# Attention phase: finer interleaving of score matmuls, value matmuls and the next quad's maximum tiles in the tensor-engine step loop

A Trainium2 kernel in raw Bass, reviewed for correctness before it was run.

## The reference

~~~python
import numpy as np
import jax
import jax.numpy as jnp
def _softmax(x, axis=-1):
    return jax.nn.softmax(x, axis=axis)
def _gelu(x):
    return jax.nn.gelu(x, approximate=True)
def _silu(x):
    return jax.nn.silu(x)
def _sigmoid(x):
    return jax.nn.sigmoid(x)
def _layernorm(x, axis=-1, eps=1e-05):
    m = jnp.mean(x, axis=axis, keepdims=True)
    v = jnp.var(x, axis=axis, keepdims=True)
    return (x - m) / jnp.sqrt(v + eps)
def _scatter_add(tgt, idx, src, axis=0):
    return tgt.at[idx].add(src)
def _segment_sum(src, seg, n):
    return jax.ops.segment_sum(src, seg, n)
kernel_name = 'mk_cond_seq_d4_seqx_r4_55b397'
def setup_inputs(seed: int=0):
    np.random.seed(seed)
    _w = jnp.asarray
    def _rec_inputs():
        import jax
        import jax.numpy as jnp
        _rk = jax.random.key(seed)
        x = 7.22e-05 + 1 * jax.random.normal(jax.random.fold_in(_rk, 1), (2, 1024, 256), jnp.float32)
        _lenS = 1024 - jax.random.randint(jax.random.fold_in(_rk, 7), (2,), 0, max(1, 1024 // 4) + 1, jnp.int32)
        _lenS2 = 1024 - jax.random.randint(jax.random.fold_in(_rk, 8), (2,), 0, max(1, 1024 // 4) + 1, jnp.int32)
        cond_256 = -0.0209273 + 1.04763 * jax.random.normal(jax.random.fold_in(_rk, 11), (2, 64), jnp.float32)
        return (x, cond_256)
    x, cond_256 = _rec_inputs()
    def _L0_cond_setup():
        import jax, jax.numpy as jnp
        import numpy as np
        from math import sqrt
        D_MODEL = 256
        N_HEADS = 16
        D_T = 64
        D_HID = 4 * D_MODEL
        EPS = 1e-06
        def _rmsnorm(x):
            return x * jax.lax.rsqrt(jnp.mean(x * x, axis=-1, keepdims=True) + EPS)
        def _ada_rmsnorm(x, t, gamma_w, beta_w):
            gamma = (t @ gamma_w.T)[:, None, :]
            beta = (t @ beta_w.T)[:, None, :]
            return gamma * _rmsnorm(x) + beta
        def _attention(x, W_q, W_k, W_v, W_o):
            b, l, dm = x.shape
            d_head = dm // N_HEADS
            scale = sqrt(N_HEADS / dm)
            def split(y):
                return y.reshape(b, l, N_HEADS, d_head).transpose(0, 2, 1, 3)
            q = split(x @ W_q.T)
            k = split(x @ W_k.T)
            v = split(x @ W_v.T)
            attn = jax.nn.softmax(scale * jnp.einsum('bnqd,bnkd->bnqk', q, k), axis=-1)
            o = jnp.einsum('bnqk,bnkd->bnqd', attn, v)
            o = o.transpose(0, 2, 1, 3).reshape(b, l, dm)
            return o @ W_o.T
        def _swiglu(x, gate_w, hidden_w, out_w, out_b):
            return jax.nn.silu(x @ gate_w.T) * (x @ hidden_w.T) @ out_w.T + out_b
        key = jax.random.key(seed)
        ks = jax.random.split(key, 16)
        s = 0.02
        inp = {'x': jax.random.normal(ks[0], (4, 512, D_MODEL), dtype=jnp.float32), 't': jax.random.normal(ks[1], (4, D_T), dtype=jnp.float32), 'attn_gamma_w': jax.random.normal(ks[2], (D_MODEL, D_T), dtype=jnp.float32) * s, 'attn_beta_w': jax.random.normal(ks[3], (D_MODEL, D_T), dtype=jnp.float32) * s, 'W_q': jax.random.normal(ks[4], (D_MODEL, D_MODEL), dtype=jnp.float32) * s, 'W_k': jax.random.normal(ks[5], (D_MODEL, D_MODEL), dtype=jnp.float32) * s, 'W_v': jax.random.normal(ks[6], (D_MODEL, D_MODEL), dtype=jnp.float32) * s, 'W_o': jax.random.normal(ks[7], (D_MODEL, D_MODEL), dtype=jnp.float32) * s, 'attn_alpha_w': jax.random.normal(ks[8], (D_MODEL, D_T), dtype=jnp.float32) * s, 'ffn_gamma_w': jax.random.normal(ks[9], (D_MODEL, D_T), dtype=jnp.float32) * s, 'ffn_beta_w': jax.random.normal(ks[10], (D_MODEL, D_T), dtype=jnp.float32) * s, 'gate_w': jax.random.normal(ks[11], (D_HID, D_MODEL), dtype=jnp.float32) * s, 'hidden_w': jax.random.normal(ks[12], (D_HID, D_MODEL), dtype=jnp.float32) * s, 'out_w': jax.random.normal(ks[13], (D_MODEL, D_HID), dtype=jnp.float32) * s, 'out_b': jnp.zeros((D_MODEL,), dtype=jnp.float32), 'ffn_alpha_w': jax.random.normal(ks[14], (D_MODEL, D_T), dtype=jnp.float32) * s}
        return inp
    _L0_cond_all = _L0_cond_setup()
    _L0_cond_in = {k: v for k, v in _L0_cond_all.items() if k in ('attn_gamma_w', 'attn_beta_w', 'W_q', 'W_k', 'W_v', 'W_o', 'attn_alpha_w', 'ffn_gamma_w', 'ffn_beta_w', 'gate_w', 'hidden_w', 'out_w', 'out_b', 'ffn_alpha_w')}
    del _L0_cond_all
    def _L1_cond_setup():
        import jax, jax.numpy as jnp
        import numpy as np
        EPS = 1e-05
        key = jax.random.key(seed)
        k1, k2, k3, k4 = jax.random.split(key, 4)
        b, t, d, num_con = (8, 1024, 256, 64)
        return {'input': jax.random.normal(k1, (b, t, d), dtype=jnp.float32), 'convInfo': jax.random.normal(k2, (b, num_con), dtype=jnp.float32), 'weight': jnp.ones((d,), dtype=jnp.float32), 'bias': jnp.zeros((d,), dtype=jnp.float32), 'lin_w': jax.random.normal(k3, (d, num_con), dtype=jnp.float32) * (1.0 / np.sqrt(num_con)), 'lin_b': jax.random.normal(k4, (d,), dtype=jnp.float32) * 0.01}
    _L1_cond_all = _L1_cond_setup()
    _L1_cond_in = {k: v for k, v in _L1_cond_all.items() if k in ('weight', 'bias', 'lin_w', 'lin_b')}
    del _L1_cond_all
    def _L2_cond_setup():
        import jax, jax.numpy as jnp
        import numpy as np
        EPS = 1e-06
        def act_quant(x):
            scale = 127.0 / jnp.clip(jnp.max(jnp.abs(x), axis=-1, keepdims=True), 1e-05, None)
            return jnp.clip(jnp.round(x * scale), -128.0, 127.0) / scale
        def weight_quant(w):
            scale = 1.0 / jnp.clip(jnp.mean(jnp.abs(w)), 1e-05, None)
            return jnp.clip(jnp.round(w * scale), -1.0, 1.0) / scale
        key = jax.random.key(seed)
        k0, k1, k2, k3, k4 = jax.random.split(key, 5)
        B, S, D, FF, C = (4, 1024, 256, 1024, 64)
        return {'x': jax.random.normal(k0, (B, S, D), jnp.float32), 'cond': jax.random.normal(k1, (B, C), jnp.float32), 'norm_w': jax.random.normal(k2, (D, C), jnp.float32) * 0.02, 'up_w': jax.random.normal(k3, (2 * FF, D), jnp.float32) * 0.02, 'down_w': jax.random.normal(k4, (D, FF), jnp.float32) * 0.02}
    _L2_cond_all = _L2_cond_setup()
    _L2_cond_in = {k: v for k, v in _L2_cond_all.items() if k in ('norm_w', 'up_w', 'down_w')}
    del _L2_cond_all
    def _L3_cond_setup():
        import jax, jax.numpy as jnp
        import numpy as np
        DIM = 256
        BN = 128
        H = 64
        DELTA_SCALE = 0.1
        key = jax.random.key(seed)
        ks = jax.random.split(key, 10)
        B, L = (16, 512)
        def init(k, shape, fan_in):
            bound = 1.0 / np.sqrt(fan_in)
            return jax.random.uniform(k, shape, jnp.float32, -bound, bound)
        return {'x': jax.random.normal(ks[0], (B, L, DIM), jnp.float32), 'h_lang': jax.random.normal(ks[1], (B, H), jnp.float32), 'Wd': init(ks[2], (BN, DIM), DIM), 'bd': init(ks[3], (BN,), DIM), 'Wu': init(ks[4], (DIM, BN), BN), 'bu': init(ks[5], (DIM,), BN), 'Wdd': init(ks[6], (BN * DIM, H), H), 'bdd': init(ks[7], (BN * DIM,), H), 'Wdu': init(ks[8], (DIM * BN, H), H), 'bdu': init(ks[9], (DIM * BN,), H)}
    _L3_cond_all = _L3_cond_setup()
    _L3_cond_in = {k: v for k, v in _L3_cond_all.items() if k in ('Wd', 'bd', 'Wu', 'bu', 'Wdd', 'bdd', 'Wdu', 'bdu')}
    del _L3_cond_all
    return {'x': x, 'cond_256': cond_256, 'L0_cond_attn_gamma_w': _L0_cond_in['attn_gamma_w'], 'L0_cond_attn_beta_w': _L0_cond_in['attn_beta_w'], 'L0_cond_W_q': _L0_cond_in['W_q'], 'L0_cond_W_k': _L0_cond_in['W_k'], 'L0_cond_W_v': _L0_cond_in['W_v'], 'L0_cond_W_o': _L0_cond_in['W_o'], 'L0_cond_attn_alpha_w': _L0_cond_in['attn_alpha_w'], 'L0_cond_ffn_gamma_w': _L0_cond_in['ffn_gamma_w'], 'L0_cond_ffn_beta_w': _L0_cond_in['ffn_beta_w'], 'L0_cond_gate_w': _L0_cond_in['gate_w'], 'L0_cond_hidden_w': _L0_cond_in['hidden_w'], 'L0_cond_out_w': _L0_cond_in['out_w'], 'L0_cond_out_b': _L0_cond_in['out_b'], 'L0_cond_ffn_alpha_w': _L0_cond_in['ffn_alpha_w'], 'L1_cond_weight': _L1_cond_in['weight'], 'L1_cond_bias': _L1_cond_in['bias'], 'L1_cond_lin_w': _L1_cond_in['lin_w'], 'L1_cond_lin_b': _L1_cond_in['lin_b'], 'L2_cond_norm_w': _L2_cond_in['norm_w'], 'L2_cond_up_w': _L2_cond_in['up_w'], 'L2_cond_down_w': _L2_cond_in['down_w'], 'L3_cond_Wd': _L3_cond_in['Wd'], 'L3_cond_bd': _L3_cond_in['bd'], 'L3_cond_Wu': _L3_cond_in['Wu'], 'L3_cond_bu': _L3_cond_in['bu'], 'L3_cond_Wdd': _L3_cond_in['Wdd'], 'L3_cond_bdd': _L3_cond_in['bdd'], 'L3_cond_Wdu': _L3_cond_in['Wdu'], 'L3_cond_bdu': _L3_cond_in['bdu']}
def reference(x, cond_256, L0_cond_attn_gamma_w, L0_cond_attn_beta_w, L0_cond_W_q, L0_cond_W_k, L0_cond_W_v, L0_cond_W_o, L0_cond_attn_alpha_w, L0_cond_ffn_gamma_w, L0_cond_ffn_beta_w, L0_cond_gate_w, L0_cond_hidden_w, L0_cond_out_w, L0_cond_out_b, L0_cond_ffn_alpha_w, L1_cond_weight, L1_cond_bias, L1_cond_lin_w, L1_cond_lin_b, L2_cond_norm_w, L2_cond_up_w, L2_cond_down_w, L3_cond_Wd, L3_cond_bd, L3_cond_Wu, L3_cond_bu, L3_cond_Wdd, L3_cond_bdd, L3_cond_Wdu, L3_cond_bdu):
    import jax
    import jax.numpy as jnp
    def _L0_cond_ref(x, t, attn_gamma_w, attn_beta_w, W_q, W_k, W_v, W_o, attn_alpha_w, ffn_gamma_w, ffn_beta_w, gate_w, hidden_w, out_w, out_b, ffn_alpha_w):
        import jax, jax.numpy as jnp
        import numpy as np
        from math import sqrt
        D_MODEL = 256
        N_HEADS = 16
        D_T = 64
        D_HID = 4 * D_MODEL
        EPS = 1e-06
        def _rmsnorm(x):
            return x * jax.lax.rsqrt(jnp.mean(x * x, axis=-1, keepdims=True) + EPS)
        def _ada_rmsnorm(x, t, gamma_w, beta_w):
            gamma = (t @ gamma_w.T)[:, None, :]
            beta = (t @ beta_w.T)[:, None, :]
            return gamma * _rmsnorm(x) + beta
        def _attention(x, W_q, W_k, W_v, W_o):
            b, l, dm = x.shape
            d_head = dm // N_HEADS
            scale = sqrt(N_HEADS / dm)
            def split(y):
                return y.reshape(b, l, N_HEADS, d_head).transpose(0, 2, 1, 3)
            q = split(x @ W_q.T)
            k = split(x @ W_k.T)
            v = split(x @ W_v.T)
            attn = jax.nn.softmax(scale * jnp.einsum('bnqd,bnkd->bnqk', q, k), axis=-1)
            o = jnp.einsum('bnqk,bnkd->bnqd', attn, v)
            o = o.transpose(0, 2, 1, 3).reshape(b, l, dm)
            return o @ W_o.T
        def _swiglu(x, gate_w, hidden_w, out_w, out_b):
            return jax.nn.silu(x @ gate_w.T) * (x @ hidden_w.T) @ out_w.T + out_b
        a_alpha = (t @ attn_alpha_w.T)[:, None, :]
        x = x + a_alpha * _attention(_ada_rmsnorm(x, t, attn_gamma_w, attn_beta_w), W_q, W_k, W_v, W_o)
        f_alpha = (t @ ffn_alpha_w.T)[:, None, :]
        return x + f_alpha * _swiglu(_ada_rmsnorm(x, t, ffn_gamma_w, ffn_beta_w), gate_w, hidden_w, out_w, out_b)
    def _L1_cond_ref(input, convInfo, weight, bias, lin_w, lin_b):
        import jax, jax.numpy as jnp
        import numpy as np
        EPS = 1e-05
        mean = jnp.mean(input, axis=-1, keepdims=True)
        var = jnp.mean(jnp.square(input - mean), axis=-1, keepdims=True)
        out = (input - mean) * jax.lax.rsqrt(var + EPS) * weight + bias
        tar_bias = jnp.tanh(convInfo @ lin_w.T + lin_b)[:, None, :]
        out = out + tar_bias
        return out * weight + bias
    def _L2_cond_ref(x, cond, norm_w, up_w, down_w):
        import jax, jax.numpy as jnp
        import numpy as np
        EPS = 1e-06
        def act_quant(x):
            scale = 127.0 / jnp.clip(jnp.max(jnp.abs(x), axis=-1, keepdims=True), 1e-05, None)
            return jnp.clip(jnp.round(x * scale), -128.0, 127.0) / scale
        def weight_quant(w):
            scale = 1.0 / jnp.clip(jnp.mean(jnp.abs(w)), 1e-05, None)
            return jnp.clip(jnp.round(w * scale), -1.0, 1.0) / scale
        scale = cond @ norm_w.T + 1.0
        ms = jnp.mean(x * x, axis=-1, keepdims=True)
        h = x * (scale[:, None, :] * jax.lax.rsqrt(ms + EPS))
        u = h @ up_w.T
        val, gate = jnp.split(u, 2, axis=-1)
        h = val * jax.nn.gelu(gate, approximate=False)
        hq = h + jax.lax.stop_gradient(act_quant(h) - h)
        wq = down_w + jax.lax.stop_gradient(weight_quant(down_w) - down_w)
        y = hq @ wq.T
        return y + x
    def _L3_cond_ref(x, h_lang, Wd, bd, Wu, bu, Wdd, bdd, Wdu, bdu):
        import jax, jax.numpy as jnp
        import numpy as np
        DIM = 256
        BN = 128
        H = 64
        DELTA_SCALE = 0.1
        B, L, D = x.shape
        dWd = ((h_lang @ Wdd.T + bdd) * DELTA_SCALE).reshape(B, BN, D)
        dWu = ((h_lang @ Wdu.T + bdu) * DELTA_SCALE).reshape(B, D, BN)
        Wd_b = Wd + dWd
        Wu_b = Wu + dWu
        down = jax.nn.relu(jnp.einsum('bld,bnd->bln', x, Wd_b) + bd)
        up = jnp.einsum('bln,bdn->bld', down, Wu_b) + bu
        return x + up
    x = _L0_cond_ref(x, cond_256, L0_cond_attn_gamma_w, L0_cond_attn_beta_w, L0_cond_W_q, L0_cond_W_k, L0_cond_W_v, L0_cond_W_o, L0_cond_attn_alpha_w, L0_cond_ffn_gamma_w, L0_cond_ffn_beta_w, L0_cond_gate_w, L0_cond_hidden_w, L0_cond_out_w, L0_cond_out_b, L0_cond_ffn_alpha_w)
    x = _L1_cond_ref(x, cond_256, L1_cond_weight, L1_cond_bias, L1_cond_lin_w, L1_cond_lin_b)
    x = _L2_cond_ref(x, cond_256, L2_cond_norm_w, L2_cond_up_w, L2_cond_down_w)
    x = _L3_cond_ref(x, cond_256, L3_cond_Wd, L3_cond_bd, L3_cond_Wu, L3_cond_bu, L3_cond_Wdd, L3_cond_bdd, L3_cond_Wdu, L3_cond_bdu)
    return x
_drawn_inputs = setup_inputs
def setup_inputs(seed=0):
    import zlib
    import numpy as np
    out = dict(_drawn_inputs(seed))
    spreads = {'L0_cond_out_b': (0.0, 2.0), 'L1_cond_weight': (1.0, 0.2), 'L1_cond_bias': (0.0, 0.1)}
    factors = {'L0_cond_attn_gamma_w': 8.0,
     'L0_cond_attn_beta_w': 8.0,
     'L0_cond_W_q': 8.0,
     'L0_cond_W_k': 8.0,
     'L0_cond_W_v': 8.0,
     'L0_cond_W_o': 8.0,
     'L0_cond_attn_alpha_w': 8.0,
     'L0_cond_ffn_gamma_w': 8.0,
     'L0_cond_ffn_beta_w': 8.0,
     'L0_cond_gate_w': 8.0,
     'L0_cond_hidden_w': 8.0,
     'L0_cond_out_w': 8.0,
     'L0_cond_ffn_alpha_w': 3.934,
     'L1_cond_lin_b': 8.0,
     'L2_cond_norm_w': 8.0,
     'L2_cond_up_w': 3.346,
     'L2_cond_down_w': 3.338,
     'L3_cond_bd': 4.229,
     'L3_cond_bu': 4.323}
    for name, (base, spread) in spreads.items():
        noise = np.random.default_rng([zlib.crc32(name.encode()), seed]).standard_normal(out[name].shape)
        drawn = base * np.exp(spread * noise) if base else spread * noise
        out[name] = jnp.asarray(drawn.astype(out[name].dtype))
    for name, factor in factors.items():
        out[name] = (out[name] * factor).astype(out[name].dtype)
    return out
~~~

## The kernel before

This version passed the check below.

Parts that the change does not touch are left out, as marked.

~~~python
from contextlib import ExitStack
import concourse.bass as bass
from concourse import mybir
F32 = mybir.dt.float32
F32R = mybir.dt.float32r
BF16 = mybir.dt.bfloat16
ALU = mybir.AluOpType
ACT = mybir.ActivationFunctionType
AX = mybir.AxisListType
B, S, D = 2, 1024, 256
T = B * S
P = 128
KD = D // P
CH = 512
NCH = T // CH
HEADS, HD = 16, 16
JH = 4
NQ = HEADS // JH
QUADS = B * NQ
NCOND = 64
HID = 1024
NJ = HID // P
BN = 128
KT = S // P
ROWS = 6 * HD
MROWS = ROWS + 3
SCALE = (HEADS / D) ** 0.5
STEPS = 2 * KT
MAXTILES = JH * KT * 2
RING = 3
UCOLS = (2 * KD * HID + NJ * D) // QUADS
HGROUPS = 16
GW = 4 * CH
MAGIC = 12582912.0
AG, AB, AA, FG, FB, FA, NRM, LIN = range(8)
V_OUTB, V_W, V_B, V_LINB, V_BU, V_BD = range(6)
Q_PARTS, K_PARTS = (0, 1, 2, 0, 1, 0), (0, 0, 0, 1, 1, 2)
# ... lines 38 to 74 left out
def build(nc, x_in, cond_in, condw_in, vecs_in, w1_in, wo_in, ffn_in, up_in, down_in,
          hyp_in, wd_in, bdd_in, wu_in, bdu_in, ident_in, out):
    ctx = ExitStack()
    with ctx:
# ... lines 79 to 88 left out
        def sem(name):
            return ctx.enter_context(nc.semaphore(name))
# ... lines 91 to 120 left out
        cursor[0] = phase_at
        v_all = place("v_all", [P, QUADS, KT, JH * HD], F32)
        block_at = cursor[0]
        w1_raw = place("w1_raw", [P, KD, 3 * D], F32)
# ... lines 125 to 137 left out
        cursor[0] = block_at
        q_st = place("q_st", [P, RING, JH * S], BF16)
        k_st = place("k_st", [P, RING, JH * S], BF16)
        probs = place("probs", [P, 2, JH, CH], F32)
        av_sb = place("av_sb", [P, 2, CH], F32)
        v_aug = place("v_aug", [P, KT, JH, 2 * HD], F32)
        hyp_w = place("hyp_w", [P, 2, GW], F32)
        hyp_sb = place("hyp_sb", [P, 2, CH], F32)
        hyp_c = place("hyp_c", [P, 32], F32)
        unit_raw = place("unit_raw", [P, UCOLS], F32)
        tile_max = place("tile_max", [P, MAXTILES], F32)
        neg_max = place("neg_max", [P, P], F32)
        max_parts = place("max_parts", [32, 3, P], BF16)
# ... lines 151 to 187 left out
        ps = ctx.enter_context(nc.psum_tensor("ps", [P, 8, CH], F32))
        d_qk = nc.dram_tensor("d_qk", (2, 3, QUADS, JH * HD, S), BF16).ap()
        d_o = nc.dram_tensor("d_o", (QUADS, JH * HD, S), F32).ap()
        d_l = nc.dram_tensor("d_l", (QUADS, JH * HD, S), F32).ap()
        d_hyp = nc.dram_tensor("d_hyp", (2 * B, HGROUPS * GW), F32).ap()
        def cs(c):
            return slice(c * CH, (c + 1) * CH)
        def three(pe, dst, pairs, start=True, stop=True):
            n = len(pairs)
            for i, (w_hi, w_lo, x_hi, x_lo) in enumerate(pairs):
                nc.tensor.matmul(dst, w_hi, x_hi, start=start and i == 0, stop=False)
                nc.tensor.matmul(dst, w_lo, x_hi, start=False, stop=False)
                last = nc.tensor.matmul(dst, w_hi, x_lo, start=False, stop=stop and i == n - 1)
            return last
        x_loaded = [sem(f"x_loaded{c}") for c in range(NCH)]
# ... lines 203 to 217 left out
        with nc.Block() as block:
# ... lines 219 to 312 left out
            def _(dve):
# ... lines 314 to 345 left out
                def ternary():
                    dve.wait_ge(down_loaded, 16)
                    nc.vector.tensor_reduce(wmean[:, 0:1], down_raw[:].rearrange("p j d -> p (j d)"),
                                            axis=AX.X, op=ALU.add,
                                            apply_absolute_value=True).then_inc(wsum_done, 1)
                    dve.wait_ge(wsum_ready, 1)
                    nc.vector.tensor_scalar(wmean[:, 1:2], ps[:, 6, 0:1], 1.0 / HID, 1e-5,
# ... lines 353 to 359 left out
                    nc.vector.tensor_scalar(down_raw[:], down_q[:], -MAGIC, 1.0,
                                            ALU.add, ALU.min).then_inc(tern_step, 1)
                    dve.wait_ge(tern_step, 4)
                    nc.vector.tensor_scalar(tern[:], down_raw[:], -1.0, None,
                                            ALU.max).then_inc(tern_step, 1)
                for c in range(NCH):
# ... lines 366 to 371 left out
                    for h in range(2):
                        dve.wait_ge(v_ready, 2 * c + h + 1)
                        kt = (c % 2) * 4 + 2 * h
                        nc.vector.tensor_copy(
                            v_all[:, (c // 2) * NQ:(c // 2 + 1) * NQ, kt:kt + 2, :],
                            ps[:, 4 + h, :].rearrange("p (t q f) -> p q t f", t=2, q=NQ),
                        ).then_inc(v_copied, 1)
# ... lines 379 to 388 left out
                    nc.vector.tensor_scalar(ln_bias[:, k], tar[:, k], vecs[:, V_B, k:k + 1],
                                            vecs[:, V_W, k:k + 1], ALU.add,
                                            ALU.mult).then_inc(vec_step, 1)
                dve.wait_ge(vec_step, 2 + 2 * KD)
                for k in range(KD):
                    nc.vector.tensor_scalar(tar[:, k], ln_bias[:, k], vecs[:, V_B, k:k + 1], None,
                                            ALU.add).then_inc(vec_step, 1)
                dve.wait_ge(vec_step, 2 + 3 * KD)
                nc.vector.tensor_copy(ln_bias[:], tar[:]).then_inc(vec_step, 1)
                dve.wait_ge(ident_loaded, 16)
                nc.vector.tensor_copy(ident16[:], ident32[:]).then_inc(vec_step, 1)
            @block.tensor
            def _(pe):
                pe.wait_ge(cond_loaded, 32)
                for m in range(8):
                    for k in range(KD):
                        col = (m * KD + k) * B
                        last = nc.tensor.matmul(ps[:, 7, col:col + B],
                                                condw[:, m * D + k * P:m * D + (k + 1) * P],
                                                cond[:], start=True, stop=True)
                last.then_inc(cond_ready, 1)
                pe.wait_ge(const_set, 3)
                for c in range(NCH):
                    pe.wait_ge(sqs1_done, c + 1)
                    nc.tensor.matmul(ps[:, c, :], mean_w[:], sqs1[:, c % 2], start=True,
                                     stop=True).then_inc(stat1_ready, 1)
                pe.wait_ge(w_lo_done, 1)
                for c in range(NCH):
                    pe.wait_ge(h_hi_done, 2 * c + 2)
                    pe.wait_ge(h_lo_done, 2 * c + 2)
                    for m in range(4):
                        if c == 0:
                            pe.wait_ge(std1_done, m + 1)
                        else:
                            pe.wait_ge(rem_done, 4 * (c - 1) + m + 1)
                        three(pe, ps[:, m, :], [
                            (w1_hi[:, k, m * P:(m + 1) * P], w1_lo[:, k, m * P:(m + 1) * P],
                             h_hi[:, k, cs(c)], h_lo[:, k, cs(c)]) for k in range(KD)
                        ]).then_inc(qk_ready, 1)
                    for t in range(CH // P):
                        if c >= 1 and t % 2 == 0:
                            pe.wait_ge(v_copied, 2 * (c - 1) + t // 2 + 1)
                        ts = slice(c * CH + t * P, c * CH + (t + 1) * P)
                        last = three(pe, ps[:, 4 + t // 2, (t % 2) * D:(t % 2 + 1) * D], [
                            (h_hi[:, k, ts], h_lo[:, k, ts], w1_hi[:, k, 2 * D:],
                             w1_lo[:, k, 2 * D:]) for k in range(KD)])
                        if t % 2:
                            last.then_inc(v_ready, 1)
                    if c == 1:
                        pe.wait_ge(wsum_done, 1)
                        nc.tensor.matmul(ps[:, 6, 0:1], mean_w[:], wmean[:, 0:1], start=True,
                                         stop=True).then_inc(wsum_ready, 1)
        stack_loaded, neg_loaded = sem("stack_loaded"), sem("neg_loaded")
        ones_set, v_ones_set = sem("ones_set"), sem("v_ones_set")
        hypc_zeroed, hypc_loaded = sem("hypc_zeroed"), sem("hypc_loaded")
        max_ready, max_done = sem("max_ready"), sem("max_done")
        neg_ready, neg_t_ready, neg_split = sem("neg_ready"), sem("neg_t_ready"), sem("neg_split")
        neg_zeroed = sem("neg_zeroed")
        st_ready = sem("st_ready")
        exp_done = sem("exp_done")
        av_done = sem("av_done")
        av_out = sem("av_out")
        av_stored = [sem("av_stored0"), sem("av_stored1")]
        v_staged = sem("v_staged")
        hyp_loaded = [sem("hyp_loaded0"), sem("hyp_loaded1")]
        hyp_ready, hyp_out = sem("hyp_ready"), sem("hyp_out")
        hyp_stored = [sem("hyp_stored0"), sem("hyp_stored1")]
        unit_loaded, unit_hi, unit_lo = sem("unit_loaded"), sem("unit_hi"), sem("unit_lo")
        gen_loaded, gen_base_loaded, gen_step = (sem("gen_loaded"), sem("gen_base_loaded"),
                                                 sem("gen_step"))
        ST_BANK, AV_BANK, HYP_BANK, MAX_BANK = 0, 4, 5, 6
        STACK_INC = 16 * 2 * len(Q_PARTS)
        def stack(buf, slot, rows, at, width):
            if isinstance(slot, int):
                return buf[0:rows, slot, at:at + width]
            flat = buf[0:rows].rearrange("p r c -> p (r c)")
            return flat[:, bass.ds(slot * (JH * S) + at, width)]
        with nc.Block() as block:
            @block.sync
            def _(sp):
                def load_stack(quad, slot):
                    for t, (buf, which) in enumerate(((q_st, Q_PARTS), (k_st, K_PARTS))):
                        for g, part in enumerate(which):
                            src = d_qk[t, part].rearrange("i (p j) t -> i p (j t)", j=JH)
                            if isinstance(quad, int):
                                src = src[quad]
                            else:
                                src = src[bass.ds(quad, 1)].rearrange("i p f -> (i p) f")
                            flat = buf[HD * g:HD * (g + 1)].rearrange("p r c -> p (r c)")
                            dst = (flat[:, slot * JH * S:(slot + 1) * JH * S]
                                   if isinstance(slot, int)
                                   else flat[:, bass.ds(slot * (JH * S), JH * S)])
                            sp.dma_start(dst, src).then_inc(stack_loaded, 16)
                def load_neg(quad, slot):
                    for g in range(3):
                        flat = q_st[ROWS + g:ROWS + g + 1].rearrange("p r c -> p (r c)")
                        dst = (flat[:, slot * JH * S:(slot + 1) * JH * S] if isinstance(slot, int)
                               else flat[:, bass.ds(slot * (JH * S), JH * S)])
                        sp.dma_start(dst.rearrange("o (r q) -> o r q", q=P),
                                     max_parts[:, g, :]).then_inc(neg_loaded, 16)
                def load_group(group, gi):
                    src = (hyp_in[:, group * GW:(group + 1) * GW] if isinstance(group, int)
                           else hyp_in[:, bass.ds(group * GW, GW)])
                    sp.dma_start(hyp_w[:, gi], src).then_inc(hyp_loaded[gi], 16)
                def store_group(i, gi):
                    sp.wait_ge(hyp_out, 2 * i + gi + 2)
                    for j in range(4):
                        col = (2 * i + gi) * GW + j * CH
                        dst = (d_hyp[:, col:col + CH] if isinstance(i, int)
                               else d_hyp[:, bass.ds(col, CH)])
                        sp.dma_start(dst, hyp_sb[32 * j:32 * j + 2 * B, gi, :]).then_inc(
                            hyp_stored[gi], 16)
                def load_unit(i):
                    src = (ffn_in[:, i * UCOLS:(i + 1) * UCOLS] if isinstance(i, int)
                           else ffn_in[:, bass.ds(i * UCOLS, UCOLS)])
                    sp.dma_start(unit_raw[:], src).then_inc(unit_loaded, 16)
                def store_av(i, c):
                    sp.wait_ge(av_out, 2 * i + c + 2)
                    for j in range(JH):
                        for dram, row in ((d_o, 32 * j), (d_l, 32 * j + HD)):
                            if isinstance(i, int):
                                dst = dram[i, HD * j:HD * (j + 1), cs(c)]
                            else:
                                dst = dram[bass.ds(i, 1), HD * j:HD * (j + 1), cs(c)].rearrange(
                                    "i p t -> (i p) t")
                            sp.dma_start(dst, av_sb[row:row + HD, c, :]).then_inc(
                                av_stored[c], 16)
                def quad_moves(i, more, refill):
                    sp.wait_ge(hyp_ready, 2 * i + 1)
                    if more:
                        load_group(2 * i + 2, 0)
                    store_group(i, 0)
                    store_av(i, 0)
                    sp.wait_ge(hyp_ready, 2 * i + 2)
                    if more:
                        load_group(2 * i + 3, 1)
                    store_group(i, 1)
                    if more:
                        sp.wait_ge(unit_lo, i + 1)
                        load_unit(i + 1)
                        sp.wait_ge(neg_split, 4 * i + 8)
                        load_neg(i + 1, (i + 1) % RING)
                    if refill:
                        sp.wait_ge(st_ready, (i + 1) * (2 * STEPS))
                        sp.wait_ge(stack_loaded, (i + 3) * STACK_INC)
                        load_stack(i + 3, i % RING)
                    store_av(i, 1)
# ... lines 536 to 548 left out
                for quad in (1, 2):
                    sp.wait_ge(stack_loaded, quad * STACK_INC)
                    load_stack(quad, quad)
                sp.wait_ge(neg_split, 4)
                load_neg(0, 0)
                with sp.Fori(0, QUADS - RING) as i:
                    quad_moves(i, True, True)
                with sp.Fori(QUADS - RING, QUADS - 1) as i:
                    quad_moves(i, True, False)
                quad_moves(QUADS - 1, False, False)
                for gi in range(2):
# ... lines 560 to 571 left out
            def _(pool):
                nc.gpsimd.memset(hyp_c[:], 0.0).then_inc(hypc_zeroed, 1)
                pool.wait_ge(hypc_zeroed, 1)
                nc.gpsimd.memset(k_st[ROWS:P], 1.0).then_inc(ones_set, 1)
                pool.wait_ge(ones_set, 1)
                nc.gpsimd.memset(neg_max[:], 0.0).then_inc(neg_zeroed, 1)
# ... lines 578 to 581 left out
                with pool.Fori(0, QUADS) as i:
                    pool.wait_ge(av_done, i * STEPS + 2)
                    for k0, k1 in ((0, 2), (2, KT)):
                        src = v_flat[:, bass.ds(i * (KT * JH * HD) + k0 * JH * HD,
                                                (k1 - k0) * JH * HD)]
                        nc.gpsimd.tensor_copy(
# ... lines 588 to 598 left out
            def _(act):
                def exponentials(i, s):
                    g = i * STEPS + s
                    act.wait_ge(av_done, g + 1)
                    for pair in range(2):
                        act.wait_ge(st_ready, 2 * g + pair + 1)
                        nc.scalar.activation(probs[:, s % 2, 2 * pair:2 * pair + 2, :],
                                             ps[:, ST_BANK + 2 * pair:ST_BANK + 2 * pair + 2, :],
                                             ACT.Exp, scale=SCALE).then_inc(exp_done, 1)
                def sums_out(i, c):
                    act.wait_ge(av_done, i * STEPS + (KT * (c + 1) + 2))
                    act.wait_ge(av_stored[c], i * 128 + 16)
                    nc.scalar.copy(av_sb[:, c, :], ps[:, AV_BANK, :]).then_inc(av_out, 1)
# ... lines 612 to 615 left out
                def quad_exps(i, last):
                    for s in range(STEPS):
                        if s + 1 < STEPS:
                            exponentials(i, s + 1)
                        elif not last:
                            exponentials(i + 1, 0)
                        if s % KT == KT - 1:
                            sums_out(i, s // KT)
                        if s in (5, 12):
                            generated_out(i, s // KT)
                act.sem_inc(exp_done, 2)
                act.sem_inc(av_out, 1)
                act.sem_inc(hyp_out, 1)
                exponentials(0, 0)
                with act.Fori(0, QUADS - 1) as i:
                    quad_exps(i, False)
                quad_exps(QUADS - 1, True)
            @block.vector
            def _(dve):
                def quad_maxima(quad):
                    for n in range(MAXTILES):
                        dve.wait_ge(max_ready, quad * MAXTILES + n + 1)
                        nc.vector.reduce_max(tile_max[:, n:n + 1], ps[:, MAX_BANK + n % 2, :],
                                             AX.X).then_inc(max_done, 1)
                    dve.wait_ge(max_done, quad * MAXTILES + MAXTILES)
                    nc.vector.tensor_reduce(neg_max[:, 0:MAXTILES // 2],
                                            tile_max[:].rearrange("p (q h) -> p q h", h=2),
                                            axis=AX.X, op=ALU.max,
                                            negate=True).then_inc(neg_ready, 1)
                    dve.wait_ge(neg_t_ready, quad + 1)
                    if not isinstance(quad, int):
                        dve.wait_ge(neg_loaded, quad * 48)
                    neg_t = ps[0:32, MAX_BANK, 0:P]
                    nc.vector.tensor_copy(max_parts[:, 0], neg_t).then_inc(neg_split, 1)
                    dve.wait_ge(neg_split, quad * 4 + 1)
                    nc.vector.tensor_tensor(max_rem[:], neg_t, max_parts[:, 0],
                                            ALU.subtract).then_inc(neg_split, 1)
                    dve.wait_ge(neg_split, quad * 4 + 2)
                    nc.vector.tensor_copy(max_parts[:, 1], max_rem[:]).then_inc(neg_split, 1)
                    dve.wait_ge(neg_split, quad * 4 + 3)
                    nc.vector.tensor_tensor(max_parts[:, 2], max_rem[:], max_parts[:, 1],
                                            ALU.subtract).then_inc(neg_split, 1)
                dve.wait_ge(neg_zeroed, 1)
                quad_maxima(0)
                with dve.Fori(1, QUADS) as quad:
                    quad_maxima(quad)
                dve.wait_ge(gen_base_loaded, 64)
                dve.wait_ge(gen_loaded, 16 * 4 * B)
                step = 0
                jobs = []
                for b in range(B):
                    jobs.append((hd[:, b], bdd_raw[:], wd_raw[:], wd_hi[:, b], wd_lo[:, b]))
                    jobs.append((hu[:, b], bdu_raw[:], wu_raw[:], wu_hi[:, b], wu_lo[:, b]))
                for gen, bias, _, _, _ in jobs:
                    nc.vector.tensor_tensor(gen, gen, bias, ALU.add).then_inc(gen_step, 1)
                dve.wait_ge(gen_step, 4)
                for gen, _, base, _, _ in jobs:
                    nc.vector.scalar_tensor_tensor(gen, gen, 0.1, base, ALU.mult,
                                                   ALU.add).then_inc(gen_step, 1)
                dve.wait_ge(gen_step, 8)
                for gen, _, _, hi, _ in jobs:
                    nc.vector.tensor_copy(hi, gen).then_inc(gen_step, 1)
                dve.wait_ge(gen_step, 12)
                for gen, _, _, hi, lo in jobs:
                    nc.vector.tensor_tensor(lo, gen, hi.bitcast(F32),
                                            ALU.subtract).then_inc(gen_step, 1)
            @block.tensor
            def _(pe):
                def max_tile(quad, slot, n):
                    j, qt_, half = n // (2 * KT), n // 2 % KT, n % 2
                    if n == 0 and not isinstance(quad, int):
                        pe.wait_ge(neg_split, quad * 4)
                    elif n >= 2 or not isinstance(quad, int):
                        pe.wait_ge(max_done, quad * MAXTILES + (n - 1))
                    nc.tensor.matmul(ps[:, MAX_BANK + n % 2, :],
                                     stack(q_st, slot, ROWS, j * S + qt_ * P, P),
                                     stack(k_st, slot, ROWS, j * S + half * CH, CH),
                                     start=True, stop=True).then_inc(max_ready, 1)
                def transpose_maxima(quad):
                    pe.wait_ge(neg_ready, quad + 1)
                    nc.tensor.transpose(ps[:, MAX_BANK, 0:P], neg_max[:],
                                        ident32[:]).then_inc(neg_t_ready, 1)
                def scores(i, slot, s):
                    c, kt = s // KT, s % KT
                    for pair in range(2):
                        pe.wait_ge(exp_done, (i * STEPS + s) * 2 + (pair + 1))
                        for j in (2 * pair, 2 * pair + 1):
                            last = nc.tensor.matmul(
                                ps[:, ST_BANK + j, :],
                                stack(k_st, slot, MROWS, j * S + kt * P, P),
                                stack(q_st, slot, MROWS, j * S + c * CH, CH),
                                start=True, stop=True)
                        last.then_inc(st_ready, 1)
                def values(i, s):
                    c, kt = s // KT, s % KT
                    if s in (0, 2):
                        pe.wait_ge(v_staged, 2 * i + (1 if s == 0 else 2))
                    if kt == 0:
                        pe.wait_ge(av_out, 2 * i + (c + 1))
                    pe.wait_ge(exp_done, (i * STEPS + s) * 2 + 4)
                    for j in range(JH):
                        last = nc.tensor.matmul(ps[32 * j:32 * j + 32, AV_BANK, :],
                                                v_aug[:, kt, j, :], probs[:, s % 2, j, :],
                                                start=kt == 0, stop=kt == KT - 1)
                    last.then_inc(av_done, 1)
                def generate(i, gi):
                    pe.wait_ge(hyp_loaded[gi], 16 * i + 16)
                    pe.wait_ge(hyp_out, 2 * i + (gi + 1))
                    for j in range(4):
                        last = nc.tensor.matmul(ps[32 * j:32 * j + 32, HYP_BANK, :], hyp_c[:],
                                                hyp_w[:, gi, j * CH:(j + 1) * CH],
                                                start=True, stop=True)
                    last.then_inc(hyp_ready, 1)
                def quad_products(i, last):
                    cur = i % RING
                    nxt = (i + 1) % RING
                    n = 0
                    for s in range(STEPS):
                        if s + 1 < STEPS:
                            scores(i, cur, s + 1)
                        elif not last:
                            pe.wait_ge(neg_loaded, (i + 2) * 48)
                            scores(i + 1, nxt, 0)
                        values(i, s)
                        if s in (3, 10):
                            generate(i, s // KT)
                        if not last:
                            if s == 0:
                                pe.wait_ge(stack_loaded, (i + 2) * STACK_INC)
                            while n < min(MAXTILES, 5 * (s + 1)):
                                max_tile(i + 1, nxt, n)
                                n += 1
                            if s == 13:
                                transpose_maxima(i + 1)
                pe.sem_inc(av_done, 2)
                pe.wait_ge(stack_loaded, STACK_INC)
                for n in range(MAXTILES):
                    max_tile(0, 0, n)
                transpose_maxima(0)
                pe.wait_ge(ones_set, 1)
                pe.wait_ge(neg_loaded, 48)
                pe.wait_ge(hypc_loaded, 32)
                scores(0, 0, 0)
                with pe.Fori(0, QUADS - 1) as i:
                    quad_products(i, False)
                quad_products(QUADS - 1, True)
        steps = schedule()
        ol_loaded, linv_done, onorm_done = sem("ol_loaded"), sem("linv_done"), sem("onorm_done")
        o4_hi_done, o4_lo_done = sem("o4_hi_done"), sem("o4_lo_done")
        w_ready, x1_done = sem("w_ready"), sem("x1_done")
        sq_done, sqs_done, stat_ready = sem("sq_done"), sem("sqs_done"), sem("stat_ready")
        std_done, rstd_done, xn_done = sem("std_done"), sem("rstd_done"), sem("xn_done")
        hf_done, n_hi_done, n_lo_done = sem("hf_done"), sem("n_hi_done"), sem("n_lo_done")
        g_ready, silu_done, gf_done = sem("g_ready"), sem("silu_done"), sem("gf_done")
        g_hi_done, g_lo_done, out_ready = sem("g_hi_done"), sem("g_lo_done"), sem("out_ready")
        y_out, x2_done, xc_done = sem("y_out"), sem("x2_done"), sem("xc_done")
        xr_done, x3_done = sem("xr_done"), sem("x3_done")
        u_ready, gelu_done, ht_done = sem("u_ready"), sem("gelu_done"), sem("ht_done")
        q_step, qb_done, t_ready = sem("q_step"), sem("qb_done"), sem("t_ready")
        qt_done, d_ready, y_done = sem("qt_done"), sem("d_ready"), sem("y_done")
        z_ready, x4_done, l1_ready = sem("z_ready"), sem("x4_done"), sem("l1_ready")
        dnf_done, dn_hi_done, dn_lo_done = sem("dnf_done"), sem("dn_hi_done"), sem("dn_lo_done")
        l2_ready, osb_done = sem("l2_ready"), sem("osb_done")
        out_stored = [sem("out_stored0"), sem("out_stored1")]
        up_hi_done, up_lo_done = sem("up_hi_done"), sem("up_lo_done")
        up_loaded = [sem("up_loaded0"), sem("up_loaded1")]
        def nth(kinds):
            return {st: n for n, st in enumerate(s for s in steps if s[0] in kinds)}
        stat_n = nth(("S1", "M", "V", "R"))
        root_n = nth(("S1", "V", "R"))
        norm_n = nth(("S1", "R"))
        pair_n = nth(("G", "U"))
        o4_n = nth(("N", "X"))
        def tile_no(c, t):
            return (CH // P) * c + t
        def pair_free(st):
            if st[0] == "G":
                return gf_done, NJ * st[1] + st[2] + 1
            return ht_done, 2 * tile_no(st[1], st[2]) + st[3] + 1
        pair_steps = list(pair_n)
        misc = []
        for st in steps:
            kind, c = st[0], st[1]
            tn = tile_no(c, st[2]) if kind in ("T", "D", "Z") else 0
            for f in range(KD if kind in ("W", "L2") else 1):
                root = root_n.get(st, 0) + 1
                free = {
                    "W": (x1_done, 2 * c + f + 1), "M": (xc_done, c + 1),
                    "S1": (std_done, root), "V": (std_done, root), "R": (std_done, root),
                    "T": (qt_done, tn + 1), "D": (y_done, tn + 1), "Z": (x4_done, tn + 1),
                    "L1": (dn_lo_done, c + 1), "L2": (osb_done, 2 * c + f + 1),
                }.get(kind)
                if free:
                    misc.append((st, f, free))
        misc_at = {(st, f): n for n, (st, f, _) in enumerate(misc)}
        def misc_bank(st, f=0):
            return 6 + misc_at[st, f] % 2
        def o4_read(n):
            kind, c = list(o4_n)[n]
            return (w_ready, 2 * c + 2) if kind == "N" else (l1_ready, c + 1)
        def sq_read(n):
            st = list(root_n)[n]
            return (n_lo_done, 2 * norm_n[st] + 2) if st in norm_n else (sqs_done, stat_n[st] + 1)
        with nc.Block() as block:
            @block.sync
            def _(sp):
                def load_chunk(c):
                    if c:
                        sp.wait_ge(o4_lo_done, o4_n["N", c - 1] + 1)
                    b, half = c // 2, c % 2
                    for k in range(KD):
                        for dst, dram in ((o_c, d_o), (l_c, d_l)):
                            rows = dram[b * NQ + 2 * k:b * NQ + 2 * k + 2, :, cs(half)]
# ... lines 829 to 840 left out
                for st in steps:
                    if st[0] == "N" and st[1] >= 2:
                        load_chunk(st[1])
                    if st[0] == "L2":
# ... lines 845 to 962 left out
            def _(dve):
# ... lines 964 to 977 left out
                for st in steps:
# ... lines 979 to 1065 left out
                    elif kind == "Q":
# ... lines 1067 to 1072 left out
                        nc.vector.tensor_reduce(a[:, 0:1], h, axis=AX.X, op=ALU.max,
                                                apply_absolute_value=True).then_inc(q_step, 1)
                        dve.wait_ge(q_step, 7 * n + 1)
                        nc.vector.tensor_scalar(a[:, 1:2], a[:, 0:1], 1e-5, None,
# ... lines 1077 to 1087 left out
                        dve.wait_ge(q_step, 7 * n + 6)
                        nc.vector.tensor_scalar(h, h, 127.0, MAGIC, ALU.min,
                                                ALU.add).then_inc(q_step, 1)
                        dve.wait_ge(q_step, 7 * n + 7)
# ... lines 1092 to 1111 left out
                    elif kind == "L2":
                        for f in range(KD):
# ... lines 1114 to 1116 left out
                            nc.vector.scalar_tensor_tensor(
                                osb[:, f], ps[:, misc_bank(st, f), :], vecs[:, V_BU, f:f + 1],
                                xc[:, f], ALU.add, ALU.add).then_inc(osb_done, 1)
            @block.tensor
            def _(pe):
                def take_misc(st, f=0):
# ... lines 1123 to 1131 left out
                for st in steps:
# ... lines 1133 to 1142 left out
                    elif kind in ("S1", "M", "V", "R"):
                        dst = take_misc(st)
                        pe.wait_ge(sqs_done, stat_n[st] + 1)
                        nc.tensor.matmul(dst, mean_w[:], sqs[:], start=True,
                                         stop=True).then_inc(stat_ready, 1)
                    elif kind == "G":
                        j = st[2]
# ... lines 1150 to 1161 left out
                    elif kind == "O":
# ... lines 1163 to 1165 left out
                        pe.wait_ge(g_lo_done, n + 1)
                        if c and j == 0:
                            pe.wait_ge(y_out, 2 * c)
                        for f in range(KD):
# ... lines 1170 to 1189 left out
                    elif kind == "T":
# ... lines 1191 to 1193 left out
                        for j in range(NJ):
                            last = nc.tensor.transpose(dst[:, j * P:(j + 1) * P],
                                                       qb[:, n % 2, j * P:(j + 1) * P], ident16[:])
                        last.then_inc(t_ready, 1)
                    elif kind == "D":
# ... lines 1199 to 1201 left out
                        for j in range(NJ):
                            last = nc.tensor.matmul(dst[:, 0:D], qt[:, j], tern[:, j],
                                                    start=j == 0, stop=j == NJ - 1)
                        last.then_inc(d_ready, 1)
                    elif kind == "Z":
# ... lines 1207 to 1209 left out
                        for k in range(KD):
                            last = nc.tensor.transpose(dst[:, k * P:(k + 1) * P],
                                                       ytok[:, n % 2, k * P:(k + 1) * P],
                                                       ident32[:])
# ... lines 1214 to 1227 left out
def laid_out(x, cond_256, L0_cond_attn_gamma_w, L0_cond_attn_beta_w, L0_cond_W_q, L0_cond_W_k,
# ... lines 1229 to 1241 left out
    bd = np.concatenate([L3_cond_bd, np.zeros(D - BN, L3_cond_bd.dtype)])
    vecs = np.stack([L0_cond_out_b, L1_cond_weight, L1_cond_bias, L1_cond_lin_b, L3_cond_bu, bd])
    tiles = L0_cond_out_w.T.reshape(NJ, P, D).transpose(1, 0, 2).reshape(P, NJ * D)
    gate_hidden = halves(np.concatenate([L0_cond_gate_w.T, L0_cond_hidden_w.T], axis=1))
# ... lines 1246 to 1265 left out
def kernel(**inputs):
# ... lines 1267 to 1271 left out
    for name, a in laid_out(**{k: np.asarray(v) for k, v in inputs.items()}).items():
        a = np.ascontiguousarray(a)
        arrays[f"in_{name}"] = a
        args.append(nc.dram_tensor(f"in_{name}", a.shape, mybir.dt.from_np(a.dtype),
                                   kind="ExternalInput").ap())
    y = nc.dram_tensor("out_y", (D, T), F32, kind="ExternalOutput").ap()
# ... lines 1278 to 1281 left out
~~~

## The change

The tensor engine works on quad `i` while it also computes the 64 score tiles whose row maxima quad `i + 1` needs. Those tiles used to run in a burst of five after the values matmuls of each step. The new version issues one after each pair of score banks and three after the values, as set by `MAX_AFTER = (1, 1, 3)`. The vector engine then drains banks 6 and 7 while the tensor engine does other work, so less time goes to waiting on `max_done` and `exp_done`.

~~~diff
--- before.py
+++ after.py
@@ -455,8 +455,9 @@
         hyp_stored = [sem("hyp_stored0"), sem("hyp_stored1")]
         unit_loaded, unit_hi, unit_lo = sem("unit_loaded"), sem("unit_hi"), sem("unit_lo")
         gen_loaded, gen_base_loaded, gen_step = (sem("gen_loaded"), sem("gen_base_loaded"),
                                                  sem("gen_step"))
+        MAX_AFTER = (1, 1, 3)
         ST_BANK, AV_BANK, HYP_BANK, MAX_BANK = 0, 4, 5, 6
         STACK_INC = 16 * 2 * len(Q_PARTS)
         def stack(buf, slot, rows, at, width):
             if isinstance(slot, int):
@@ -694,19 +695,18 @@
                 def transpose_maxima(quad):
                     pe.wait_ge(neg_ready, quad + 1)
                     nc.tensor.transpose(ps[:, MAX_BANK, 0:P], neg_max[:],
                                         ident32[:]).then_inc(neg_t_ready, 1)
-                def scores(i, slot, s):
+                def scores(i, slot, s, pair):
                     c, kt = s // KT, s % KT
-                    for pair in range(2):
-                        pe.wait_ge(exp_done, (i * STEPS + s) * 2 + (pair + 1))
-                        for j in (2 * pair, 2 * pair + 1):
-                            last = nc.tensor.matmul(
-                                ps[:, ST_BANK + j, :],
-                                stack(k_st, slot, MROWS, j * S + kt * P, P),
-                                stack(q_st, slot, MROWS, j * S + c * CH, CH),
-                                start=True, stop=True)
-                        last.then_inc(st_ready, 1)
+                    pe.wait_ge(exp_done, (i * STEPS + s) * 2 + (pair + 1))
+                    for j in (2 * pair, 2 * pair + 1):
+                        last = nc.tensor.matmul(
+                            ps[:, ST_BANK + j, :],
+                            stack(k_st, slot, MROWS, j * S + kt * P, P),
+                            stack(q_st, slot, MROWS, j * S + c * CH, CH),
+                            start=True, stop=True)
+                    last.then_inc(st_ready, 1)
                 def values(i, s):
                     c, kt = s // KT, s % KT
                     if s in (0, 2):
                         pe.wait_ge(v_staged, 2 * i + (1 if s == 0 else 2))
@@ -730,33 +730,37 @@
                     cur = i % RING
                     nxt = (i + 1) % RING
                     n = 0
                     for s in range(STEPS):
-                        if s + 1 < STEPS:
-                            scores(i, cur, s + 1)
-                        elif not last:
+                        if s == 0 and not last:
+                            pe.wait_ge(stack_loaded, (i + 2) * STACK_INC)
+                        if s + 1 == STEPS and not last:
                             pe.wait_ge(neg_loaded, (i + 2) * 48)
-                            scores(i + 1, nxt, 0)
-                        values(i, s)
-                        if s in (3, 10):
-                            generate(i, s // KT)
-                        if not last:
-                            if s == 0:
-                                pe.wait_ge(stack_loaded, (i + 2) * STACK_INC)
-                            while n < min(MAXTILES, 5 * (s + 1)):
-                                max_tile(i + 1, nxt, n)
-                                n += 1
-                            if s == 13:
-                                transpose_maxima(i + 1)
+                        for part in range(3):
+                            if part == 2:
+                                values(i, s)
+                                if s in (3, 10):
+                                    generate(i, s // KT)
+                            elif s + 1 < STEPS:
+                                scores(i, cur, s + 1, part)
+                            elif not last:
+                                scores(i + 1, nxt, 0, part)
+                            for _ in range(MAX_AFTER[part]):
+                                if not last and n < MAXTILES:
+                                    max_tile(i + 1, nxt, n)
+                                    n += 1
+                        if s == 13 and not last:
+                            transpose_maxima(i + 1)
                 pe.sem_inc(av_done, 2)
                 pe.wait_ge(stack_loaded, STACK_INC)
                 for n in range(MAXTILES):
                     max_tile(0, 0, n)
                 transpose_maxima(0)
                 pe.wait_ge(ones_set, 1)
                 pe.wait_ge(neg_loaded, 48)
                 pe.wait_ge(hypc_loaded, 32)
-                scores(0, 0, 0)
+                for pair in range(2):
+                    scores(0, 0, 0, pair)
                 with pe.Fori(0, QUADS - 1) as i:
                     quad_products(i, False)
                 quad_products(QUADS - 1, True)
         steps = schedule()
~~~

## The check

The check is the build for the chip, then a run in the instruction-level simulator with its race detector on. The run must end, and the outputs must be finite and agree with the reference within bounds. The ways it can end:

A. it passes
B. a data race: two accesses to the same memory (SBUF, PSUM or DRAM) that nothing orders, a PSUM bank conflict among them
C. a semaphore race: a wait that different increments can meet, or an increment or clear that is not ordered with a wait and can change what the wait sees
D. deadlock or hang: instructions wait on each other for ever, whether the build finds the cycle, the simulator stops, or the run times out
E. NaN or inf turns up in an output or on the way
F. wrong values: finite, but they differ from the reference by more than the check allows
G. a read of memory that was never written or still holds another tile's data, or an access out of bounds
H. the build refuses the kernel: no space, an operand or instruction that the hardware rules do not allow, or a check of the builder such as low-precision accumulation
I. the chip stops the program with an error

## The review, before the run

Only the tensor-engine stream of the attention block changes. The risks are therefore a wait placed too late or too early, a changed tile count, and a bank reused before its reader has finished.

**Tile count.** `MAXTILES` is 4·8·2 = 64 and `MAX_AFTER` sums to 5. Steps 0 to 11 issue 60 tiles, and step 12 issues 1 + 1 + 2. The guard `not last and n < MAXTILES` stops there. `transpose_maxima(i + 1)` still runs at `s == 13`, after `values(i, 13)` as before. `max_ready` gains 64 per quad, which matches `quad * MAXTILES + n + 1` on the vector engine.

**Stack loads.** The first tile of quad `i + 1` now comes after pair 0 of step 1's scores, earlier than before. The wait `pe.wait_ge(stack_loaded, (i + 2) * STACK_INC)` has moved with it to the head of step 0, so it still precedes the first read. It cannot hang. Quads 1 and 2 are preloaded, and a later quad `i + 1` is loaded in `quad_moves(i - 2)`. That load needs, among other older work, `st_ready >= (i - 1) * 32`, the split of quad `i - 1` and older stores, all produced before `quad_products(i)` starts. The sync engine's own wait before each reload keeps increments from different stacks apart.

**Banks 6 and 7.**
- Tile 0 of quad `q` waits `neg_split >= 4q`, after the vector engine's last read of the transposed maxima in bank 6.
- Tile 1 waits `max_done >= 64q`, after the previous quad's tile 63 was read from bank 7.
- Tile `n >= 2` waits `64q + n - 1`, so tile `n - 2` in the same bank has been read.

These waits sit inside `max_tile`, so they travel with the tiles and do not depend on the surrounding order.

**Score banks 0–3.** Pair `p` of global step `g` waits `exp_done >= 2g + p + 1`. With the initial 2, that is the exponential of step `g - 1`, pair `p`. Splitting the function leaves the thresholds and the order of `st_ready` increments unchanged: pair 0, then pair 1, two per step. The prologue calls both pairs, so the first two increments remain.

**Circular waits.** The new place to doubt is a maximum tile between score pairs, because a stall there delays pair 1 and hence the exponentials.
- The vector engine's tile loop waits on `max_ready` only, never on the scalar engine.
- Its quad tail waits on `neg_t_ready` and on `neg_loaded` at `quad * 48`. For tile 0 of quad `i + 1`, that tail belongs to quad `i`. Its transpose ran in the previous quad (or the prologue), and the load it needs is `load_neg(i - 1)`.
- `exponentials` at `g` needs values of `g - 2`, and values of `g` need the exponentials of `g`. The relative order of scores and values on the tensor engine is unchanged.
- Tiles 0 and 1 now precede `values(i, 0)` and its `v_staged` wait. The staging waits on `av_done` of the previous quad, not on these tiles.

**Quad hand-over.** At `s == 15` the wait `neg_loaded >= (i + 2) * 48` precedes both pairs of `scores(i + 1, nxt, 0, part)`. All 64 tiles were issued by step 12, so none falls there. `load_neg` follows `neg_split >= 4i + 8`, which follows those tiles, and it writes rows 96–98 that the maximum tiles do not read.

**Refill.** `load_stack(i + 3, i % RING)` waits for all 32 score increments of quad `i`. Quad `i`'s maximum tiles precede its scores in the tensor stream, as before.

**Accumulation.** Bank 4 stays open across a half of eight steps. The inserted matmuls with `start=True` write banks 6 and 7. The Trainium skill's PSUM page limits the clearing of written bits to the output's own bank, so the running sums survive.

**Last quad.** `last=True` skips both moved waits and all tiles, and at step 15 issues no scores.

**Numerics and build.** Operands, shapes and dtypes are the same, and only issue order differs. `_` and `part` are local names, and `MAX_AFTER` is defined before use. Dynamic slot expressions for `cur` and `nxt` alternate more often, which could touch register use. No new kind of expression appears.

Least trusted place: tiles 0 and 1 at step 0, ahead of `values(i, 0)`. The counts above close it.

A 94%, B 1.5%, C 1%, D 1.5%, E 0.3%, F 0.7%, G 0.3%, H 0.5%, I 0.2%

Forecast: A.

## The result

The version passed the check.

## Why

The version passed. The kernel before passed too, and the diff leaves every wait inside `max_tile`, `values`, `generate` and `transpose_maxima` as it was. What remains is whether the new order on the tensor engine keeps every wait reachable and early enough.

**Stack of the next quad.** The first maximum tile of quad `i + 1` now follows pair 0 of step 1's scores, ahead of `values(i, 0)`. `pe.wait_ge(stack_loaded, (i + 2) * STACK_INC)` moved to the head of step 0, before that tile. Had it stayed after `values(i, 0)`, tiles 0 and 1 of quad `i + 1` would have read `q_st` and `k_st` ahead of their `stack_loaded` wait (not run). Quad 1 would still have been covered, because the sync engine waits for its stack before `load_neg(0, 0)`, and the prologue waits for that load. The earlier wait is reachable. Quads 1 and 2 are preloaded, and later ones are loaded in `quad_moves(i - 2)`, which needs nothing from `quad_products(i)`.

**Tiles 0 and 1 before `values(i, 0)`.** Tile 0 of quad `i + 1` waits `neg_split >= 4i + 4`, and tile 1 waits `max_done >= 64(i + 1)`. For `i >= 1`, step 15 of the previous quad waited `neg_loaded >= 48(i + 1)`. That includes `load_neg(i, …)`, issued after `neg_split >= 4i + 4`. For `i = 0` the prologue's `pe.wait_ge(neg_loaded, 48)` does the same. The split itself follows `dve.wait_ge(max_done, quad * MAXTILES + MAXTILES)`. Both waits are therefore already met, and neither tile can hold up the values.

**Tiles from 2 on.** Tile `n` waits for `64(i + 1) + n - 1` in `max_done`, which is the reading of tile `n - 2` in the same bank. The vector engine needs only `max_ready` for that reading. A tile between two score pairs can delay the scalar engine but cannot wait on it.

**Score pairs.** At global step `g`, pair `p` waits `exp_done >= 2g + p + 1`. With the two starting increments, this is the exponential of pair `p` at step `g - 1`. `st_ready` still rises pair 0, then pair 1. The prologue loop keeps this true from the start. With only `scores(0, 0, 0, 0)`, the second increment would have come from pair 0 of step 1. The scalar engine would then have read banks 2 and 3 for step 0 without any step 0 scores in them (not run).

**Tile count.** Twelve steps of 1 + 1 + 3 give 60 tiles, and step 12 gives the last four. `transpose_maxima(i + 1)` at `s == 13` follows all 64, and the `neg_loaded` wait at step 15 follows the transpose. Had `MAX_AFTER` summed to 4, tiles would have run through step 15. The transpose at step 13 would then have waited on `neg_ready`, which needs tiles that stand later in the same stream, and the kernel would have hung (not run).

**Banks.** Scores use 0 to 3, values 4, generation 5 and maxima 6 and 7. The running sums in bank 4 already stayed open across inserted maximum tiles in the old order.

The evidence does not settle whether the new order is faster, since no time is shown. The left-out lines, such as `generated_out` and most of the value staging, can be judged only by their being unchanged and by the two passes.

## On a chip

A simulator pass does not show how long the stalls on `max_done` and `exp_done` last on a chip, so the gain sought by the finer interleaving is open; no chip run is shown. The Trainium skill's PSUM page says two engines in one bank and quadrant at once raise an error on hardware. By the code, the tensor engine's waits on `max_done`, `neg_ready`, `neg_split`, `exp_done` and `av_out`, together with the readers' waits on `max_ready`, `neg_t_ready`, `st_ready` and `av_done`, keep writer and reader apart in the score, value and maximum banks, whatever the timing.

## The review in hindsight

The forecast was right. Two steps decided it: noticing that the `stack_loaded` wait "has moved with it to the head of step 0", and observing that the waits in `max_tile` "travel with the tiles and do not depend on the surrounding order".

It named tiles 0 and 1 at step 0 as the least trusted place and closed it by showing that no cycle exists. A stronger argument was available in the code. The `neg_loaded` wait before the scores of step 0 of a quad already implies that quad's split is finished, so the waits of both tiles are met before `quad_products(i)` begins. This is a shorter proof, not a correction.

## What to carry to other kernels

When work is moved earlier in one engine's stream, check that each wait guarding its operands moved with it, and that what the wait needs does not come from an instruction now placed after it. Count the moved work over the loop, and confirm that whatever consumes the whole set still follows its last item. When a helper is split into parts, check that every caller, prologue included, still makes all the increments in the old order.
